# A change to a kernel

A Trainium2 kernel in Tile. Each change is traced through the code before it is run; then its result is given, and at the end why.

## The inputs

The reference program's inputs, by name, type and shape:

~~~text
L0_attn_resid: float32 [4, 512, 512]
L0_attn_Wq: float32 [512, 512]
L0_attn_Wk: float32 [512, 128]
L0_attn_Wv: float32 [512, 128]
L0_attn_Wo: float32 [512, 512]
L0_ffn_W_gate: float32 [1376, 512]
L0_ffn_W_up: float32 [1376, 512]
L0_ffn_W_down: float32 [512, 1376]
~~~

## The kernel

This version passes the check below.

~~~python
import math
from collections import deque
from contextlib import ExitStack
import numpy as np
import concourse.bass as bass
import concourse.tile as tile
from concourse import mybir
from concourse.bass import ts
from concourse.masks import make_identity
from concourse._compat import with_exitstack
F32 = mybir.dt.float32
AF = mybir.ActivationFunctionType
ALU = mybir.AluOpType
PSUM = bass.MemoryType.PSUM
B, T, D = 4, 512, 512
NH, NKV, DH = 32, 8, 16
FF = 1376
P = 128
NT = T // P
NK = D // P
NF = (FF + P - 1) // P
EPS = 1e-5
MASKED = -1e30
BIG = 3.0e38
HEAD_ROWS = np.array(
    [
        (4 * (4 * t + r) + 2 * u + hf) * DH + d
        for t in range(2)
        for u in range(2)
        for r in range(4)
        for hf in range(2)
        for d in range(DH)
    ]
)
KEY_ROWS = np.array([(4 * t + r) * DH + d for r in range(4) for t in range(2) for d in range(DH)])
ROTATE = [16 * hf + (d + 8) % 16 for hf in range(2) for d in range(DH)]
SWAP = [(d + 16) % 32 for d in range(32)]
GROUPS = [(b, m, hf) for b in range(B) for m in range(4) for hf in range(2)]
def rope_table():
    f = np.float32
    idx = np.arange(0, DH, 2, dtype=f) / f(DH)
    freq = f(1.0 / (2.0 * math.pi)) * np.power(f(500000.0), -idx)
    factor, lo, hi, length = f(32.0), f(1.0), f(4.0), f(1024.0)
    scaled = np.where(freq < lo / length, freq / factor, freq)
    smooth = np.clip((length * freq - lo) / (hi - lo), f(0.0), f(1.0))
    mixed = (f(1.0) - smooth) * (freq / factor) + smooth * freq
    freq = np.where((freq >= lo / length) & (freq <= hi / length), mixed, scaled).astype(f)
    phase = f(2.0 * math.pi) * np.arange(T, dtype=f)[None, :] * freq[:, None]
    cos, sin = np.cos(phase), np.sin(phase)
    row = np.arange(P)
    d = row % DH
    sign = np.where(d < DH // 2, -1.0, 1.0).astype(f)[:, None]
    first = (row % 32 < DH).astype(f)[:, None]
    ones = [(row % 32 == at).astype(f)[:, None] for at in (16, 0)]
    return np.concatenate([cos[d % 8], sin[d % 8] * sign, first, f(1.0) - first, *ones], axis=1).astype(f)
@with_exitstack
def preln_block_kernel(
    ctx: ExitStack,
    tc: tile.TileContext,
    x: bass.AP,
    wq: bass.AP,
    wk: bass.AP,
    wv: bass.AP,
    wo: bass.AP,
    wg: bass.AP,
    wu: bass.AP,
    wd: bass.AP,
    rope: bass.AP,
    out: bass.AP,
):
    nc = tc.nc
    const = ctx.enter_context(tc.tile_pool(name="const", bufs=1))
    work = ctx.enter_context(tc.tile_pool(name="work", bufs=1))
    small = ctx.enter_context(tc.tile_pool(name="small", bufs=4))
    ps_sc = ctx.enter_context(tc.tile_pool(name="ps_sc", bufs=1, space=PSUM))
    ps_av = ctx.enter_context(tc.tile_pool(name="ps_av", bufs=1, space=PSUM))
    ps_mm = ctx.enter_context(tc.tile_pool(name="ps_mm", bufs=3, space=PSUM))
    dram = ctx.enter_context(tc.tile_pool(name="dram", bufs=1, space=bass.MemoryType.DRAM))
    ctx.enter_context(tc.manual_schedule())
    ident = const.tile([P, P], F32, name="ident")
    make_identity(nc, ident)
    neghalf = const.tile([P, 1], F32, name="neghalf")
    nc.gpsimd.memset(neghalf, -0.5)
    mask = const.tile([P, T], F32, name="mask")
    nc.gpsimd.memset(mask, 0.0)
    nc.gpsimd.affine_select(
        out=mask[:, T - P :],
        in_=mask[:, T - P :],
        compare_op=ALU.is_ge,
        fill=MASKED,
        base=0,
        pattern=[[-1, P]],
        channel_multiplier=1,
    )
    shared = const.tile([P, 3, 2, NK, P], F32, name="shared")
    flat = shared.rearrange("p a b k m -> p (a b k m)")
    wq_sb = flat[:, : NK * D].rearrange("p (k m) -> p k m", k=NK)
    wk_sb, wv_sb = shared[:, 2, 0, :, :], shared[:, 2, 1, :, :]
    wo_sb = const.tile([P, NK, D], F32, name="wo_sb")
    wd_sb = const.tile([P, NF, D], F32, name="wd_sb")
    rope_sb = const.tile([P, 2 * T + 4], F32, name="rope_sb")
    cos, sin = rope_sb[:, 0:T], rope_sb[:, T : 2 * T]
    first, second, one16, one0 = (rope_sb[:, 2 * T + n : 2 * T + n + 1] for n in range(4))
    halves = (first, second)
    low = [const.tile([P, NT, P], F32, name=f"low{hf}") for hf in range(2)]
    homes = [const.tile([P, NF, T], F32, name=f"home{n}") for n in range(3)] + [wd_sb]
    spill = dram.tile([P, NF, T], F32, name="spill")
    def values(n):
        return homes[n][:, 8:11, :].rearrange("p a c -> p (a c)").rearrange("p (j g d) -> p j g d", j=NT, g=NKV)
    cx = [const.tile([P, T], F32, name=f"cx{m}") for m in range(4)]
    e0 = const.tile([P, 4, T], F32, name="e0")
    e1 = const.tile([P, 4, T], F32, name="e1")
    e2 = const.tile([P, 4, 2 * P], F32, name="e2")
    xnTs = {"": const.tile([P, NK, T], F32, name="xnT")}
    xnTs[1] = homes[3][:, :NK, :]
    def xnT_of(b):
        return xnTs.get(b, xnTs[""])
    pairs = [ps_sc.tile([P, 2, T], F32, name=f"sc{n}") for n in range(2)]
    sc = [pairs[r // 2][:, r % 2, :] for r in range(4)]
    av = ps_av.tile([P, T], F32, name="av")
    def load_w(t, src):
        nc.sync.dma_start(out=t, in_=src.rearrange("(k p) m -> p k m", p=P))
    full = deque()
    thin = [True]
    def bank():
        while len(full) > 1:
            full.popleft()()
        return ps_mm.tile([P, T], F32, tag="mm", name="mm")
    xr = {}
    def load_xr(b, i):
        t = work.tile([P, D], F32, tag="xr", name="xr", bufs=6)
        nc.sync.dma_start(out=t, in_=x[b, ts(i, P), :])
        xr[b, i] = t
    def statistics(src):
        st = small.tile([P, 6], F32, tag="st", name="st")
        mv = small.tile([P, 2], F32, tag="mv", name="mv")
        rstd = small.tile([P, 1], F32, tag="rstd", name="rstd")
        nc.vector.bn_stats(st, src)
        nc.vector.bn_aggr(mv, st)
        nc.vector.tensor_scalar(rstd, mv[:, 1:2], EPS, None, ALU.add)
        nc.gpsimd.tensor_tensor(rstd, rstd, neghalf, ALU.pow)
        return src, mv, rstd
    def normalised(dst, found):
        src, mv, rstd = found
        nc.vector.tensor_scalar(dst, src, mv[:, 0:1], rstd, ALU.subtract, ALU.mult)
    aside, later, later_act = deque(), deque(), deque()
    def do(queue, n=1):
        for _ in range(min(n, len(queue))):
            queue.popleft()()
    def transposed(xn, i, xnT):
        pt = bank()
        for k in range(NK):
            nc.tensor.transpose(pt[:, ts(k, P)], xn[:, ts(k, P)], ident)
        src = pt.rearrange("p (k q) -> p k q", k=NK)
        if i % 2 and not thin[0]:
            nc.vector.tensor_copy(xnT[:, :, ts(i, P)], src)
        else:
            nc.scalar.copy(xnT[:, :, ts(i, P)], src)
    def halved(products, finish):
        made = {}
        def one():
            made["ps"] = bank()
            for step in products[: len(products) // 2]:
                step(made["ps"])
        def two():
            for step in products[len(products) // 2 :]:
                step(made["ps"])
            if thin[0]:
                full.append(lambda: finish(made["ps"]))
            else:
                finish(made["ps"])
        return one, two
    def projected(w, m, xnT, finish):
        def product(ps, k):
            nc.tensor.matmul(ps, lhsT=w[:, k, ts(m, P)], rhs=xnT[:, k, :], start=k == 0, stop=k == NK - 1)
        one, two = halved([lambda ps, k=k: product(ps, k) for k in range(NK)], finish)
        return (1.72, one), (1.72, two)
    def rotated(ps, dst, engine=nc.gpsimd):
        rot = work.tile([P, T], F32, tag="rot", name="rot", bufs=4)
        nc.vector.stream_shuffle(rot, ps, ROTATE)
        engine.tensor_tensor(rot, rot, sin, ALU.mult)
        nc.vector.tensor_tensor(dst, ps, cos, ALU.mult)
        engine.tensor_tensor(dst, dst, rot, ALU.add)
    def projections(b, n, early=False):
        home, xa, found, xn = homes[n], {}, {}, {}
        xnT = xnT_of(b)
        def load(i):
            if early:
                xa[i] = xr[b, i]
            else:
                xa[i] = work.tile([P, D], F32, tag="xa", name="xa", bufs=4)
                nc.sync.dma_start(out=xa[i], in_=x[b, ts(i, P), :])
        def norm(i):
            if i < NT:
                found[i] = statistics(xa[i])
            if i > 0:
                xn[i - 1] = work.tile([P, D], F32, tag="xa", name="xa", bufs=4) if early else xa[i - 1]
                normalised(xn[i - 1], found[i - 1])
        def keys():
            def finish(ps):
                kr = work.tile([P, T], F32, tag="rot", name="kr", bufs=4)
                rotated(ps, kr, nc.vector if early else nc.gpsimd)
                def spread():
                    ks = work.tile([P, T], F32, tag="rot", name="ks", bufs=4)
                    nc.vector.stream_shuffle(ks, kr, SWAP)
                    for t, hf, src in ((0, 0, kr), (1, 1, kr), (0, 1, ks), (1, 0, ks)):
                        nc.gpsimd.tensor_scalar(
                            home[:, 4 + 2 * t + hf, :], src, halves[hf], (one16, one0)[hf], ALU.mult, ALU.add
                        )
                if early:
                    spread()
                else:
                    aside.appendleft(spread)
            return projected(wk_sb, 0, xnT, finish)
        def vals():
            def product(ps, i, k):
                nc.tensor.matmul(
                    ps[:, ts(i, P)],
                    lhsT=xnT[:, k, ts(i, P)],
                    rhs=wv_sb[:, k, :],
                    start=k == 0,
                    stop=k == NK - 1,
                )
            def finish(ps):
                nc.scalar.copy(
                    values(n)[:, :, :, DH : 2 * DH].rearrange("p i g d -> p (i g) d"),
                    ps.rearrange("p (a d) -> p a d", d=DH),
                )
            steps = [lambda ps, i=i, k=k: product(ps, i, k) for i in range(NT) for k in range(NK)]
            one, two = halved(steps, finish)
            return (1.8, one), (1.8, two)
        def queries(m):
            engine = nc.vector if early and m == 0 else nc.gpsimd
            return projected(wq_sb, m, xnT, lambda ps: rotated(ps, home[:, m, :], engine))
        def begin():
            for i in range(NT):
                load(i)
            for i in range(NT + 1):
                aside.append(lambda i=i: norm(i))
        def tail(i):
            while i not in xn:
                do(aside)
            transposed(xn[i], i, xnT)
        turned = [(0.45, lambda i=i: tail(i)) for i in range(NT)]
        rest = [*keys(), *queries(0), *vals()]
        for m in range(1, 4):
            rest += queries(m)
        return (0.0, begin), turned, rest
    def attended(b):
        found, xn = {}, {}
        def norm(i):
            if i < NT:
                found[i] = statistics(xr[b, i])
            if i > 0:
                xn[i - 1] = work.tile([P, D], F32, tag="xa", name="xn", bufs=4)
                normalised(xn[i - 1], found[i - 1])
        def outp(i):
            def product(ps, m):
                nc.tensor.matmul(ps, lhsT=cx[m][:, ts(i, P)], rhs=wo_sb[:, m, :], start=m == 0, stop=m == 3)
            def finish(ps):
                nc.vector.tensor_tensor(xr[b, i], ps, xr[b, i], ALU.add)
                aside.append(lambda: norm(i))
                if i == NT - 1:
                    aside.append(lambda: norm(NT))
            one, two = halved([lambda ps, m=m: product(ps, m) for m in range(4)], finish)
            return (1.72, one), (1.72, two)
        def tail(i):
            while i not in xn:
                do(aside)
            transposed(xn[i], i, xnTs[""])
        def begin():
            if (b, 0) not in xr:
                for i in range(NT):
                    load_xr(b, i)
        first = [(0.0, begin), *(step for i in range(NT) for step in outp(i))]
        return first, [(0.45, lambda i=i: tail(i)) for i in range(NT)]
    wgu = {}
    def load_f(c):
        if c >= B * NF or c in wgu:
            return
        f = c % NF
        n = min(P, FF - f * P)
        t = shared[:, c % 3, :, :, :]
        for a, w in enumerate((wg, wu)):
            load_w(t[:, a, :, :n], w[:, f * P : f * P + n])
        wgu[c] = t
    def hidden(b, n):
        gs = {}
        def half(f, a):
            c = b * NF + f
            m = min(P, FF - f * P)
            def product(ps, k):
                if a == 0 and k == 0:
                    load_f(c + 2)
                nc.tensor.matmul(
                    ps[:m, :], lhsT=wgu[c][:, a, k, :m], rhs=xnTs[""][:, k, :], start=k == 0, stop=k == NK - 1
                )
            def finish(ps):
                if a == 0:
                    gs[f] = work.tile([P, T], F32, tag="g", name="g", bufs=2)
                    nc.scalar.activation(gs[f][:m, :], ps[:m, :], AF.Tanh, scale=0.5)
                    nc.vector.scalar_tensor_tensor(gs[f][:m, :], gs[f][:m, :], 1.0, ps[:m, :], ALU.add, ALU.mult)
                else:
                    nc.vector.tensor_tensor(homes[n][:m, f, :], ps[:m, :], gs[f][:m, :], ALU.mult)
            one, two = halved([lambda ps, k=k: product(ps, k) for k in range(NK)], finish)
            return (1.72, one), (1.72, two)
        return [step for f in range(NF) for a in range(2) for step in half(f, a)]
    def down(b, n, tiles=range(NT)):
        py = {}
        def part(i, lo, hi):
            if lo == 0:
                py[i] = bank()
            for f in range(lo, hi):
                m = min(P, FF - f * P)
                nc.tensor.matmul(
                    py[i], lhsT=homes[n][:m, f, ts(i, P)], rhs=wd_sb[:m, f, :], start=f == 0, stop=f == NF - 1
                )
            if hi == NF:
                nc.vector.scalar_tensor_tensor(xr[b, i], py[i], 0.5, xr[b, i], ALU.mult, ALU.add)
                nc.sync.dma_start(out=out[b, ts(i, P), :], in_=xr[b, i])
        for i in tiles:
            for lo, hi in ((0, 2), (2, 4), (4, 6), (6, 8), (8, NF)):
                yield 0.858 * (hi - lo), lambda i=i, lo=lo, hi=hi: part(i, lo, hi)
    qa = {}
    def masked(g):
        if g >= len(GROUPS):
            return
        b, m, hf = GROUPS[g]
        qa[g] = work.tile([P, T], F32, tag="qa", name="qa", bufs=2)
        nc.gpsimd.tensor_scalar(qa[g], homes[HOME[b]][:, m, :], halves[hf], 1.0, ALU.mult, ALU.mult)
    def keys_of(g):
        b, m, hf = GROUPS[g]
        return homes[HOME[b]][:, 4 + 2 * (m // 2) + hf, :]
    def scores(g, at):
        if g >= len(GROUPS):
            return
        k = keys_of(g)
        for i, c in at:
            for r in range(4):
                rows = slice(32 * r, 32 * r + 32)
                n = P * (i + 1)
                nc.tensor.matmul(
                    sc[r][:, c : c + n], lhsT=qa[g][rows, ts(i, P)], rhs=k[rows, :n], start=True, stop=True
                )
    def greatest(g, at, lo, hi):
        if g >= len(GROUPS):
            return
        hf = GROUPS[g][2]
        copy = work.tile([P, 2, T], F32, tag="copy", name="copy", bufs=2)
        nc.scalar.copy(copy[:, :, lo:hi], pairs[1][:, :, lo:hi])
        def maxima(pair, src):
            for i, c in at:
                n = P * (i + 1)
                for r in range(2):
                    junk = work.tile([P, T], F32, tag="junk", name="junk")
                    row = 32 * (2 * pair + r) + 16 * (1 - hf)
                    nc.vector.tensor_tensor_reduce(
                        out=junk[:, :n],
                        in0=src[:, r, c : c + n],
                        in1=mask[:, T - n :],
                        scale=-1.0,
                        scalar=BIG,
                        op0=ALU.add,
                        op1=ALU.min,
                        accum_out=low[hf][:, i, row : row + 1],
                    )
        maxima(0, pairs[0])
        if lo == 0:
            do(full, len(full))
        maxima(1, copy)
        do(full, len(full))
    def lowered(g):
        if g >= len(GROUPS):
            return
        pt = bank()
        for i in range(NT):
            nc.tensor.transpose(pt[:, ts(i, P)], low[GROUPS[g][2]][:, i, :], ident)
        nc.vector.tensor_tensor(qa[g], qa[g], pt, ALU.add)
    def lowered_scores(g, at):
        k = keys_of(g)
        for j, c in at:
            for r in range(4):
                rows = slice(32 * r, 32 * r + 32)
                nc.tensor.matmul(
                    sc[r][:, c : c + T - P * j], lhsT=k[rows, ts(j, P)], rhs=qa[g][rows, P * j :], start=True, stop=True
                )
    def probabilities(at, e, width):
        for n in (1, 0):
            nc.scalar.activation(
                e[:, 2 * n : 2 * n + 2, :], pairs[n][:, :, :width], AF.Exp, scale=1.0 / math.sqrt(DH)
            )
        for j, c in at:
            nc.gpsimd.affine_select(
                out=e[:, :, c : c + P],
                in_=e[:, :, c : c + P],
                compare_op=ALU.is_ge,
                fill=0.0,
                base=0,
                pattern=[[0, 4], [1, P]],
                channel_multiplier=-1,
            )
    us = {}
    def averages(g):
        b, m, hf = GROUPS[g]
        v = values(HOME[b])
        for j, e, c in ((0, e0, 0), (1, e1, 0), (3, e1, 3 * P), (2, e2, 0)):
            n = T - P * j
            for r in range(4):
                nc.tensor.matmul(
                    av[32 * r : 32 * r + 32, P * j :],
                    lhsT=v[:, j, 4 * (m // 2) + r, DH * (1 - hf) : DH * (3 - hf)],
                    rhs=e[:, r, c : c + n],
                    start=j == 0,
                    stop=j == 2,
                )
        def low_half():
            us[m] = work.tile([P, T], F32, tag="us", name="us")
            nc.scalar.mul(cx[m], av, first)
            nc.scalar.mul(us[m], av, second)
        def high_half():
            nc.vector.scalar_tensor_tensor(cx[m], av, second, cx[m], ALU.mult, ALU.add)
            nc.vector.scalar_tensor_tensor(us[m], av, first, us[m], ALU.mult, ALU.add)
        def inverse():
            us[m, "r"] = work.tile([P, T], F32, tag="inv", name="inv")
            nc.vector.stream_shuffle(us[m, "r"], us[m], SWAP)
        def reciprocal(n):
            r = us[m, "r"][:, ts(n, 2 * P)]
            nc.vector.reciprocal(r, r)
            nc.gpsimd.tensor_tensor(cx[m][:, ts(n, 2 * P)], cx[m][:, ts(n, 2 * P)], r, ALU.mult)
        if hf == 0:
            later_act.append(low_half)
        else:
            later.append(lambda: (high_half(), inverse()))
            later.append(lambda: reciprocal(0))
            later.append(lambda: reciprocal(1))
    HOME = {0: 0, 1: 1, 2: 2, 3: 1}
    def load_columns(t, src, lo, hi):
        nc.sync.dma_start(out=t[:, :, lo:hi], in_=src[:, lo:hi].rearrange("(k p) m -> p k m", p=P))
    for i in range(NT):
        load_xr(0, i)
    load_w(wk_sb, wk)
    nc.sync.dma_start(out=rope_sb, in_=rope)
    load_columns(wq_sb, wq, 0, P)
    (begin1, turned1, rest1), (begin2, turned2, rest2), (begin3, turned3, rest3) = (
        projections(b, b) for b in range(1, B)
    )
    begin, turned, start = projections(0, 0, early=True)
    begin[1]()
    do(aside, len(aside))
    begin1[1]()
    load_w(wv_sb, wv)
    load_columns(wq_sb, wq, P, D)
    load_w(wo_sb, wo)
    for t in low:
        nc.gpsimd.memset(t, 0.0)
    nc.gpsimd.memset(values(0), 1.0)
    thin[0] = False
    for cost, step in turned:
        step()
    for cost, step in start[:1]:
        step()
    do(aside, len(aside))
    for n in range(1, 4):
        nc.gpsimd.memset(values(n), 1.0)
    for cost, step in start[1:4]:
        step()
    masked(0)
    for cost, step in start[4:6]:
        step()
    rounds = (((3, 0),), 0, T), (((2, 0), (0, 3 * P)), 0, T), (((1, 2 * P),), 2 * P, T)
    thin[0] = True
    for at, steps in zip(rounds, ([*start[6:8]], [*start[8:10]], [*turned1, *rest1[:2]])):
        scores(0, at[0])
        greatest(0, *at)
        for cost, step in steps:
            step()
    masked(1)
    lowered(0)
    for cost, step in start[10:]:
        step()
    def fill(steps, upto, done):
        while steps and done + steps[0][0] / 2 <= upto:
            cost, step = steps.popleft()
            step()
            done += cost
        return done
    def slot(b, steps):
        steps = deque(steps)
        total = sum(cost for cost, _ in steps)
        shares = [0.17, 0.15, 0.17, 0.17, 0.17, 0.17] if b == 0 else [0.19, 0.17, 0.19, 0.2, 0.25]
        done, part, n = 0.0, 0.0, 0
        thin[0] = b == 0
        def gap():
            nonlocal done, part, n
            part += shares[n % len(shares)]
            n += 1
            done = fill(steps, total * part / 8, done)
        for g in range(8 * b, 8 * b + 8):
            if g % 8 == 7:
                do(aside, len(aside))
            lowered_scores(g, ((0, 0),))
            probabilities(((0, 0),), e0, T)
            do(later)
            if not thin[0]:
                do(aside)
            gap()
            at, lo, hi = rounds[0]
            scores(g + 1, at)
            greatest(g + 1, at, lo, hi)
            do(aside)
            gap()
            lowered_scores(g, ((1, 0), (3, 3 * P)))
            probabilities(((1, 0), (3, 3 * P)), e1, T)
            do(later_act)
            do(later)
            if not thin[0]:
                do(aside)
            gap()
            at, lo, hi = rounds[1]
            scores(g + 1, at)
            greatest(g + 1, at, lo, hi)
            if thin[0]:
                do(aside)
            gap()
            at, lo, hi = rounds[2]
            lowered_scores(g, ((2, 0),))
            scores(g + 1, at)
            greatest(g + 1, at, lo, hi)
            probabilities(((2, 0),), e2, 2 * P)
            masked(g + 2)
            gap()
            if thin[0]:
                averages(g)
                lowered(g + 1)
                do(aside)
                gap()
            else:
                lowered(g + 1)
                averages(g)
        thin[0] = False
        do(full, len(full))
        for cost, step in steps:
            step()
        do(later, len(later))
    def after(step):
        return 0.0, step
    def spilled():
        nc.scalar.dma_start(out=spill, in_=homes[3])
    def load_down():
        whole = FF // P
        load_w(wd_sb[:, :whole, :], wd[: whole * P, :])
        nc.sync.dma_start(out=wd_sb[: FF - whole * P, whole, :], in_=wd[whole * P :, :])
    def restored():
        nc.scalar.dma_start(out=homes[1], in_=spill)
    slot(0, [begin2, *rest1[2:], *turned2, begin3, *rest2, *turned3, *rest3[:-4]])
    before, behind = attended(0)
    tiles = list(down(0, 0))
    cut = len(tiles) // 2
    firsts = after(lambda: (load_f(0), load_f(1)))
    layer = hidden(0, 0)
    slot(
        1,
        [
            *before,
            *rest3[-4:],
            firsts,
            *behind,
            *layer[:4],
            after(spilled),
            *layer[4:20],
            after(load_down),
            *layer[20:],
            *tiles[:cut],
        ],
    )
    before, behind = attended(1)
    tiles, others = list(down(1, 0)), tiles[cut:]
    slot(2, [after(restored), *before, *others, *behind, *hidden(1, 0), *tiles[:cut]])
    before, behind = attended(2)
    tiles, others = list(down(2, 2)), tiles[cut:]
    slot(3, [*before, *others, *behind, *hidden(2, 2), *tiles[:cut]])
    before, behind = attended(3)
    for cost, step in [*before, *tiles[cut:], *behind, *hidden(3, 0), *down(3, 0)]:
        step()
        do(aside)
def kernel(**inputs):
    import concourse.bacc as _bacc
    from concourse.bass_utils import run_bass_kernel_spmd as _run
    a = {name: np.asarray(v) for name, v in inputs.items()}
    arrays = {
        "x": a["L0_attn_resid"],
        "wq": a["L0_attn_Wq"][:, HEAD_ROWS],
        "wk": a["L0_attn_Wk"][:, KEY_ROWS],
        "wv": a["L0_attn_Wv"],
        "wo": a["L0_attn_Wo"][HEAD_ROWS, :],
        "wg": a["L0_ffn_W_gate"].T,
        "wu": a["L0_ffn_W_up"].T,
        "wd": a["L0_ffn_W_down"].T,
        "rope": rope_table(),
    }
    nc = _bacc.Bacc("TRN2", target_bir_lowering=False, num_devices=1)
    sent, args = {}, []
    for name, v in arrays.items():
        v = np.ascontiguousarray(v)
        sent[f"in_{name}"] = v
        args.append(nc.dram_tensor(f"in_{name}", v.shape, mybir.dt.from_np(v.dtype), kind="ExternalInput").ap())
    args.append(nc.dram_tensor("out_0", (B, T, D), F32, kind="ExternalOutput").ap())
    with tile.TileContext(nc) as tc:
        preln_block_kernel(tc, *args)
    r = _run(nc, [sent], core_ids=[0])
    return r.results[0]["out_0"]
~~~

## The check

Each version is built for the chip and then run in the instruction-level simulator with its race detector on. The run must end, and the outputs must be finite and agree with the reference within bounds. A version can fail by a data race, a semaphore race, a deadlock, NaN or inf, wrong values, a read of memory that it has not written, or a refusal by the build. The simulator fills memory that was never written with NaN and refuses most reads of bytes that still belong to an earlier tile. Tile gives a tile its slot at its first write; tiles of one tag take their slots in the order in which the code first writes them, while other ready work may be reordered; a deadlock over slots is found when the kernel is built. The race detector takes semaphore waits and drains, with what follows from them, as order. Queue order serves between TensorE's matmuls and transposes, except in the row-tile case below; on another engine it does not order a compute instruction's write after an earlier compute instruction's read, whatever the distance. It also counts as data races, when nothing orders them, two engines on one PSUM bank and 32-partition quadrant, reads included; two matmuls from different row tiles of one tiling mode into one bank and quadrant; and two Pool instructions in which different Q7 cores both read or both write the same 16 partitions, the cores being counted from each operand's start partition. A wait on an engine's compute instruction covers its earlier compute instructions. Most reads of SBUF or PSUM bytes last written under another tensor's name are refused, padding included.

## Change 1, to the kernel above

~~~diff
--- before.py
+++ after.py
@@ -102,7 +102,8 @@
     cos, sin = rope_sb[:, 0:T], rope_sb[:, T : 2 * T]
     first, second, one16, one0 = (rope_sb[:, 2 * T + n : 2 * T + n + 1] for n in range(4))
     halves = (first, second)
-    low = [const.tile([P, NT, P], F32, name=f"low{hf}") for hf in range(2)]
+    low = [const.tile([P, 32], F32, name=f"low{n}") for n in range(3)]
+    lowest = [dram.tile([P, 32], F32, name=f"lowest{n}") for n in range(2)]
     homes = [const.tile([P, NF, T], F32, name=f"home{n}") for n in range(3)] + [wd_sb]
     spill = dram.tile([P, NF, T], F32, name="spill")
     def values(n):
@@ -116,7 +117,7 @@
     def xnT_of(b):
         return xnTs.get(b, xnTs[""])
     pairs = [ps_sc.tile([P, 2, T], F32, name=f"sc{n}") for n in range(2)]
-    sc = [pairs[r // 2][:, r % 2, :] for r in range(4)]
+    plain, less = pairs
     av = ps_av.tile([P, T], F32, name="av")
     def load_w(t, src):
         nc.sync.dma_start(out=t, in_=src.rearrange("(k p) m -> p k m", p=P))
@@ -326,79 +327,70 @@
         if g >= len(GROUPS):
             return
         b, m, hf = GROUPS[g]
-        qa[g] = work.tile([P, T], F32, tag="qa", name="qa", bufs=2)
+        qa[g] = work.tile([P, T], F32, tag="qa", name="qa", bufs=3)
         nc.gpsimd.tensor_scalar(qa[g], homes[HOME[b]][:, m, :], halves[hf], 1.0, ALU.mult, ALU.mult)
     def keys_of(g):
         b, m, hf = GROUPS[g]
         return homes[HOME[b]][:, 4 + 2 * (m // 2) + hf, :]
-    def scores(g, at):
+    def rows_of(r):
+        return slice(32 * r, 32 * r + 32)
+    def plain_score(g, r, i, dst):
+        k = keys_of(g)[rows_of(r), : P * (i + 1)]
+        nc.tensor.matmul(dst, lhsT=qa[g][rows_of(r), ts(i, P)], rhs=k, start=True, stop=True)
+    def less_score(g, r, j, dst):
+        k = keys_of(g)[rows_of(r), ts(j, P)]
+        nc.tensor.matmul(dst, lhsT=k, rhs=qa[g][rows_of(r), P * j :], start=True, stop=True)
+    def both_scores(h, g, visit):
+        for c, i, j, heads in visit:
+            if h < len(GROUPS):
+                for r in heads:
+                    plain_score(h, r, i, plain[:, r % 2, c : c + P * (i + 1)])
+            for r in (2, 3) if heads[0] == 0 else (0, 1):
+                less_score(g, r, j, less[:, r % 2, c : c + T - P * j])
+    def greatest(g, r, i, src):
+        n = P * (i + 1)
+        junk = work.tile([P, T], F32, tag="junk", name="junk")
+        nc.vector.tensor_tensor_reduce(
+            out=junk[:, :n],
+            in0=src,
+            in1=mask[:, T - n :],
+            scale=-1.0,
+            scalar=BIG,
+            op0=ALU.add,
+            op1=ALU.min,
+            accum_out=low[g % 3][:, NT * r + i : NT * r + i + 1],
+        )
+    def all_greatest(h, visit):
+        if h < len(GROUPS):
+            for c, i, j, heads in visit:
+                for r in heads:
+                    greatest(h, r, i, plain[:, r % 2, c : c + P * (i + 1)])
+        do(full, len(full))
+    def turned_round(g):
         if g >= len(GROUPS):
             return
-        k = keys_of(g)
-        for i, c in at:
-            for r in range(4):
-                rows = slice(32 * r, 32 * r + 32)
-                n = P * (i + 1)
-                nc.tensor.matmul(
-                    sc[r][:, c : c + n], lhsT=qa[g][rows, ts(i, P)], rhs=k[rows, :n], start=True, stop=True
-                )
-    def greatest(g, at, lo, hi):
+        t = small.tile([P, 32], F32, tag="turned", name="turned", bufs=2)
+        nc.vector.transpose(t, low[g % 3])
+        nc.sync.dma_start(out=lowest[g % 2], in_=t)
+    def laid_out(g):
         if g >= len(GROUPS):
             return
-        hf = GROUPS[g][2]
-        copy = work.tile([P, 2, T], F32, tag="copy", name="copy", bufs=2)
-        nc.scalar.copy(copy[:, :, lo:hi], pairs[1][:, :, lo:hi])
-        def maxima(pair, src):
-            for i, c in at:
-                n = P * (i + 1)
-                for r in range(2):
-                    junk = work.tile([P, T], F32, tag="junk", name="junk")
-                    row = 32 * (2 * pair + r) + 16 * (1 - hf)
-                    nc.vector.tensor_tensor_reduce(
-                        out=junk[:, :n],
-                        in0=src[:, r, c : c + n],
-                        in1=mask[:, T - n :],
-                        scale=-1.0,
-                        scalar=BIG,
-                        op0=ALU.add,
-                        op1=ALU.min,
-                        accum_out=low[hf][:, i, row : row + 1],
-                    )
-        maxima(0, pairs[0])
-        if lo == 0:
-            do(full, len(full))
-        maxima(1, copy)
-        do(full, len(full))
-    def lowered(g):
-        if g >= len(GROUPS):
-            return
-        pt = bank()
+        rows = qa[g].rearrange("(r s) (i a q) -> r s i a q", r=4, i=NT, a=4)[:, 16 * (1 - GROUPS[g][2])]
+        src = lowest[g % 2].rearrange("(a u r i) q -> u i r a q", a=4, u=2, r=4)[0]
         for i in range(NT):
-            nc.tensor.transpose(pt[:, ts(i, P)], low[GROUPS[g][2]][:, i, :], ident)
-        nc.vector.tensor_tensor(qa[g], qa[g], pt, ALU.add)
-    def lowered_scores(g, at):
-        k = keys_of(g)
-        for j, c in at:
-            for r in range(4):
-                rows = slice(32 * r, 32 * r + 32)
-                nc.tensor.matmul(
-                    sc[r][:, c : c + T - P * j], lhsT=k[rows, ts(j, P)], rhs=qa[g][rows, P * j :], start=True, stop=True
-                )
-    def probabilities(at, e, width):
-        for n in (1, 0):
-            nc.scalar.activation(
-                e[:, 2 * n : 2 * n + 2, :], pairs[n][:, :, :width], AF.Exp, scale=1.0 / math.sqrt(DH)
-            )
-        for j, c in at:
-            nc.gpsimd.affine_select(
-                out=e[:, :, c : c + P],
-                in_=e[:, :, c : c + P],
-                compare_op=ALU.is_ge,
-                fill=0.0,
-                base=0,
-                pattern=[[0, 4], [1, P]],
-                channel_multiplier=-1,
-            )
+            nc.sync.dma_start(out=rows[:, i], in_=src[i])
+    def exponentials(dst, src):
+        nc.scalar.activation(dst, src, AF.Exp, scale=1.0 / math.sqrt(DH))
+    def causal(e, c):
+        nc.gpsimd.affine_select(
+            out=e[:, :, c : c + P],
+            in_=e[:, :, c : c + P],
+            compare_op=ALU.is_ge,
+            fill=0.0,
+            base=0,
+            pattern=[[0, 4], [1, P]],
+            channel_multiplier=-1,
+        )
     us = {}
     def averages(g):
         b, m, hf = GROUPS[g]
@@ -460,23 +452,41 @@
     for cost, step in start[:1]:
         step()
     do(aside, len(aside))
-    for n in range(1, 4):
-        nc.gpsimd.memset(values(n), 1.0)
     for cost, step in start[1:4]:
         step()
     masked(0)
+    for n in range(1, 4):
+        nc.gpsimd.memset(values(n), 1.0)
     for cost, step in start[4:6]:
         step()
-    rounds = (((3, 0),), 0, T), (((2, 0), (0, 3 * P)), 0, T), (((1, 2 * P),), 2 * P, T)
+    low_heads, high_heads = (0, 1), (2, 3)
+    visits = (
+        ((0, 3, 0, low_heads),),
+        ((0, 3, 0, high_heads),),
+        ((0, 2, 1, low_heads), (3 * P, 0, 3, low_heads)),
+        ((0, 2, 1, high_heads), (3 * P, 0, 3, high_heads)),
+        ((0, 1, 2, high_heads), (2 * P, 1, 2, low_heads)),
+    )
     thin[0] = True
-    for at, steps in zip(rounds, ([*start[6:8]], [*start[8:10]], [*turned1, *rest1[:2]])):
-        scores(0, at[0])
-        greatest(0, *at)
-        for cost, step in steps:
-            step()
-    masked(1)
-    lowered(0)
-    for cost, step in start[10:]:
+    opening = deque([*start[6:], *turned1, *rest1[:4]])
+    for h in range(2):
+        masked(h)
+        for n in (0, 2, 4):
+            for c, i, j, _ in visits[n][:2] if n < 4 else visits[n][:1]:
+                for r in range(4):
+                    plain_score(h, r, i, pairs[r // 2][:, r % 2, c : c + P * (i + 1)])
+            for c, i, j, _ in visits[n][:2] if n < 4 else visits[n][:1]:
+                for r in range(4):
+                    greatest(h, r, i, pairs[r // 2][:, r % 2, c : c + P * (i + 1)])
+            do(full, len(full))
+            for _ in range(3 if len(opening) > 4 else 2):
+                if opening:
+                    opening.popleft()[1]()
+        turned_round(h)
+        if h == 0:
+            laid_out(0)
+    masked(2)
+    for cost, step in opening:
         step()
     def fill(steps, upto, done):
         while steps and done + steps[0][0] / 2 <= upto:
@@ -487,56 +497,45 @@
     def slot(b, steps):
         steps = deque(steps)
         total = sum(cost for cost, _ in steps)
-        shares = [0.17, 0.15, 0.17, 0.17, 0.17, 0.17] if b == 0 else [0.19, 0.17, 0.19, 0.2, 0.25]
-        done, part, n = 0.0, 0.0, 0
+        done, part = 0.0, 0.0
+        groups = range(8 * b, 8 * b + 8)
         thin[0] = b == 0
         def gap():
-            nonlocal done, part, n
-            part += shares[n % len(shares)]
-            n += 1
-            done = fill(steps, total * part / 8, done)
-        for g in range(8 * b, 8 * b + 8):
+            nonlocal done, part
+            part += total / 40
+            done = fill(steps, part, done)
+        for g in groups:
+            h = g + 2
             if g % 8 == 7:
                 do(aside, len(aside))
-            lowered_scores(g, ((0, 0),))
-            probabilities(((0, 0),), e0, T)
-            do(later)
-            if not thin[0]:
-                do(aside)
-            gap()
-            at, lo, hi = rounds[0]
-            scores(g + 1, at)
-            greatest(g + 1, at, lo, hi)
-            do(aside)
-            gap()
-            lowered_scores(g, ((1, 0), (3, 3 * P)))
-            probabilities(((1, 0), (3, 3 * P)), e1, T)
-            do(later_act)
-            do(later)
-            if not thin[0]:
-                do(aside)
-            gap()
-            at, lo, hi = rounds[1]
-            scores(g + 1, at)
-            greatest(g + 1, at, lo, hi)
-            if thin[0]:
-                do(aside)
-            gap()
-            at, lo, hi = rounds[2]
-            lowered_scores(g, ((2, 0),))
-            scores(g + 1, at)
-            greatest(g + 1, at, lo, hi)
-            probabilities(((2, 0),), e2, 2 * P)
-            masked(g + 2)
-            gap()
-            if thin[0]:
-                averages(g)
-                lowered(g + 1)
-                do(aside)
+            laid_out(g + 1)
+            for n, visit in enumerate(visits):
+                both_scores(h, g, visit)
+                if n == 4:
+                    exponentials(
+                        e2.rearrange("p (h r) c -> p r h c", h=2), less.rearrange("p r (h c) -> p r h c", h=2)
+                    )
+                    causal(e2, 0)
+                    masked(g + 3)
+                else:
+                    heads = slice(0, 2) if n % 2 else slice(2, 4)
+                    exponentials((e0, e0, e1, e1)[n][:, heads, :], less)
+                if n == 1:
+                    causal(e0, 0)
+                if n == 3:
+                    causal(e1, 0)
+                    causal(e1, 3 * P)
+                all_greatest(h, visit)
+                if n == 4:
+                    turned_round(h)
+                if n == 2:
+                    do(later_act)
+                if n in (0, 1, 3):
+                    do(later)
+                if n in (0, 2, 4) or not thin[0]:
+                    do(aside)
                 gap()
-            else:
-                lowered(g + 1)
-                averages(g)
+            averages(g)
         thin[0] = False
         do(full, len(full))
         for cost, step in steps:
@@ -544,6 +543,8 @@
         do(later, len(later))
     def after(step):
         return 0.0, step
+    def woven(before, others, behind):
+        return [before[0], *others[:2], *before[1:], *others[2:-1], *behind, others[-1]]
     def spilled():
         nc.scalar.dma_start(out=spill, in_=homes[3])
     def load_down():
@@ -552,7 +553,7 @@
         nc.sync.dma_start(out=wd_sb[: FF - whole * P, whole, :], in_=wd[whole * P :, :])
     def restored():
         nc.scalar.dma_start(out=homes[1], in_=spill)
-    slot(0, [begin2, *rest1[2:], *turned2, begin3, *rest2, *turned3, *rest3[:-4]])
+    slot(0, [begin2, *rest1[4:], *turned2, begin3, *rest2, *turned3, *rest3[:-4]])
     before, behind = attended(0)
     tiles = list(down(0, 0))
     cut = len(tiles) // 2
@@ -561,8 +562,10 @@
     slot(
         1,
         [
-            *before,
-            *rest3[-4:],
+            before[0],
+            *rest3[-4:-2],
+            *before[1:],
+            *rest3[-2:],
             firsts,
             *behind,
             *layer[:4],
@@ -575,12 +578,12 @@
     )
     before, behind = attended(1)
     tiles, others = list(down(1, 0)), tiles[cut:]
-    slot(2, [after(restored), *before, *others, *behind, *hidden(1, 0), *tiles[:cut]])
+    slot(2, [after(restored), *woven(before, others, behind), *hidden(1, 0), *tiles[:cut]])
     before, behind = attended(2)
     tiles, others = list(down(2, 2)), tiles[cut:]
-    slot(3, [*before, *others, *behind, *hidden(2, 2), *tiles[:cut]])
+    slot(3, [*woven(before, others, behind), *hidden(2, 2), *tiles[:cut]])
     before, behind = attended(3)
-    for cost, step in [*before, *tiles[cut:], *behind, *hidden(3, 0), *down(3, 0)]:
+    for cost, step in [*woven(before, tiles[cut:], behind), *hidden(3, 0), *down(3, 0)]:
         step()
         do(aside)
 def kernel(**inputs):
~~~

### Trace

1. Hunks in order.
 - `low` becomes three [128, 32] tiles. `lowest`, two DRAM tiles [128, 32], is new.
 - `sc` (one bank per head) becomes `plain, less = pairs`, two banks each.
 - `qa` goes from 2 to 3 buffers. `scores`, `lowered_scores`, `lowered` and `probabilities` give way to `plain_score`, `less_score`, `both_scores`, `turned_round`, `laid_out`, `exponentials` and `causal`. Tag `copy` goes and tag `turned` (2 buffers) arrives.
 - The memset of `values(1..3)` moves behind `masked(0)`.
 - `visits` replaces `rounds`, and the opening now scores groups 0 and 1.
 - `slot` works two groups ahead with five visits per group.
 - `woven` interleaves `outp`, `down` and the transposes. Slot 1's list is reordered.

2. `low` and `turned`. Does `nc.vector.transpose(t, low[g % 3])` read columns 16..31, which `accum_out=low[g % 3][:, NT * r + i : ...]` never writes (its largest column is 4*3+3 = 15)? The kept lines `for t in low: nc.gpsimd.memset(t, 0.0)` fill all 32 columns of all three tiles beforehand. The read is of written memory.

3. `laid_out` indices. The 32x32 block transpose puts low[32a+q, c] at t[32a+c, q], with c = 4r+i. The source view `(a u r i) q` has 4*2*4*4 = 128 rows, and u=0 selects c < 16. The destination is partition 32r + 16*(1-hf), column 128i + 32a + q, which is the old `row` and the right query. `masked` leaves that row zero, so overwriting equals the old add. On the SBUF side the partition comes from dim 0 alone (step 32 rows), so the DMA form is legal. The values agree.

4. Lifetime of `qa`. In trip g the readers are qa[g] (`less_score`) and qa[g+2] (`plain_score`), with `laid_out(g+1)` writing qa[g+1]. `masked(g + 3)` stands after visit 4's matmuls, the last readers of qa[g], so three slots suffice. For g=0 the opening makes 0, 1 and 2. For g=29 and later `masked` returns early.

5. Readiness of the next batch. Keys of group 8 are read at g=6. For b=1 they come from `rest1[:2]`, inside `opening` (`rest1[:4]`), and `spread` goes to `aside`, which drains over slot 0's visits 0, 2 and 4. Batches 2 and 3 are projected in slot 0 except `rest3[-4:]`, which slot 1 runs before `spilled`. `restored` is emitted in slot 2's first filling gap, ahead of `masked(24)` at g=21. Nothing is read early here.

6. Visit coverage. Plain tiles: i=3 low, i=3 high, i=2 and 0 low, i=2 and 0 high, i=1 high and low; all 16 pairs occur. Less tiles: j=0 for heads 2,3 then 0,1; j=1 and 3 likewise; j=2 for heads 0,1 at column 0 and 2,3 at column 256. For e2, `p (h r) c -> p r h c` against `p r (h c) -> p r h c` maps column half h to heads 2h and 2h+1. This matches.

7. PSUM banks of one group's matmuls. Head r reads partitions 32r..32r+31 (K=32), so r selects the row tile; M=128 covers all four quadrants. In the opening, `pairs[r // 2][:, r % 2, ...]` still gives each row tile its own bank. In visit 0, plain takes r=0 in bank 0 and r=1 in bank 1, while less takes r=2 and r=3 in its own two banks. Visit 2 adds columns 384..511 with the same r per bank. Within visits 0 to 3 each bank sees one row tile.

8. Between visits. Plain bank 0 goes from r=0 (visit 0) to r=2 (visit 1). `all_greatest` reads the first scores on VectorE in between, and the overwriting matmul has to wait for that read, which itself waited for the earlier matmul. On `less` the `exponentials` read does the same. That order is by semaphore.

9. Visit 4 is `((0, 1, 2, high_heads), (2 * P, 1, 2, low_heads))`. Trip 1 emits plain r=2 to plain bank 0 columns 0..255, r=3 to bank 1, then less r=0 to less bank 0 columns 0..255, r=1 to bank 1. Trip 2 emits plain r=0 to plain bank 0 columns 256..511, r=1 to bank 1, then less r=2 and r=3 to the less banks, columns 256..511. So plain bank 0 gets row tile 64 and then row tile 0, and less bank 0 gets row tile 0 and then row tile 64, over the same quadrants.

10. Does anything order those pairs? The readers, `exponentials(e2...)` and `all_greatest`, come only after both trips. The columns are disjoint, so there is no reader or overwrite between the pair. The intervening TensorE instructions are the other heads' matmuls; any wait they carry is for readers of visit 3, which precede trip 1. Queue order is all that remains, and between row tiles it does not serve. The Trainium skill's PSUM page states that two TensorE writes from different row tiles of one tiling mode into one bank and quadrant raise a collision. Tile gives two TensorE instructions queue order only. The suspicion stands, from g=0 on; even where `h` runs out (g=30, 31) the less half still does it.

11. `woven`. `others[:2]` opens `py` of a down tile, then `before[1:]` takes four further `mm` banks before its third part; `others[-1]` also follows four transposes. With 3 buffers, would strict rotation give the third newcomer the slot of the open `py` and deadlock? Slots come from a free pool at first write, and each `outp` bank is released by its own `finish`, so the other two slots can serve. Whether the pool ever rotates strictly is not shown; a deadlock is possible but unsupported.

12. Operands and space. `tensor_tensor_reduce` takes one PSUM input (`plain`) and `mask` from SBUF. The block transpose and DMAs touch SBUF and DRAM only. `low` shrinks and `copy` goes, against one more `qa`, so space falls.

13. Ranking. The row-tile conflict in visit 4 is present on every schedule, since neither `both_scores` nor Tile puts a wait between its two trips. The slot question of step 11 would be met earlier, at the build, but depends on an allocator behaviour that the text does not support. The forecast is a data race on the banks of `plain` and `less`.

Verdict before the run: it fails with a data race (chance of passing: 9 in 100).

### Result

The version failed with a data race.

~~~text
PsumBankConflict: PSUM bank conflict (core 0): PE WRITE(sc0_110) and the earlier PE WRITE(sc0_110) both use PSUM bank 0, partitions 0-31, and nothing orders them: the earlier instruction is PE instruction #151 and engine PE is only synchronized with PE instructions through #148. PSUM collision: two Tensor Engine matmuls from different row tiles (stationary operands at SBUF partitions 64 and 0, tiling mode 32x128) write the same PSUM bank quadrant (partitions 0-127 and 0-127) without ordering. The PE array runs different row tiles of one tiling mode concurrently; on trn2 this is NRT error 1004 (PSUM_COLLISION) at 4 or more fp32 columns per matmul and silently wrong sums at 1-2 columns.
Prior Instruction I-569 :  PE Matmult wait:S[DVE_49]>=103 out=[dt.float32@sc0_110_set:[[1024, 128], [1, 256]]] in=[dt.float32@home0_98_set+362496:[[5632, 32], [1, 256]], dt.float32@qa_466_set+32896:[[512, 32], [1, 128]]] start_tensor_calc=True stop_tensor_calc=True tile_size=(32, 128) tile_position=(64, 0) 
Current Instruction I-573 :  PE Matmult out=[dt.float32@sc0_110_set+256:[[1024, 128], [1, 256]]] in=[dt.float32@home0_98_set+2048:[[5632, 32], [1, 256]], dt.float32@qa_466_set+128:[[512, 32], [1, 128]]] start_tensor_calc=True stop_tensor_calc=True tile_size=(32, 128) tile_position=(0, 0) 
~~~

## Trying a fix

Steps 9 and 10 found this fault: PE #151 (I-569), row tile 64, and I-573, row tile 0, are the `plain` writes of `r=2` and `r=0` to `sc0_110` bank 0 in `visits[4]`; PE is synchronized only through #148. The `less` pair repeats it.

~~~diff
--- before.py
+++ after.py
@@ -341,11 +341,14 @@
         k = keys_of(g)[rows_of(r), ts(j, P)]
         nc.tensor.matmul(dst, lhsT=k, rhs=qa[g][rows_of(r), P * j :], start=True, stop=True)
+    def sides(c):
+        return (less, plain) if c == 2 * P else (plain, less)
     def both_scores(h, g, visit):
         for c, i, j, heads in visit:
+            upper, lower = sides(c)
             if h < len(GROUPS):
                 for r in heads:
-                    plain_score(h, r, i, plain[:, r % 2, c : c + P * (i + 1)])
+                    plain_score(h, r, i, upper[:, r % 2, c : c + P * (i + 1)])
             for r in (2, 3) if heads[0] == 0 else (0, 1):
-                less_score(g, r, j, less[:, r % 2, c : c + T - P * j])
+                less_score(g, r, j, lower[:, r % 2, c : c + T - P * j])
     def greatest(g, r, i, src):
         n = P * (i + 1)
@@ -365,5 +368,5 @@
             for c, i, j, heads in visit:
                 for r in heads:
-                    greatest(h, r, i, plain[:, r % 2, c : c + P * (i + 1)])
+                    greatest(h, r, i, sides(c)[0][:, r % 2, c : c + P * (i + 1)])
         do(full, len(full))
     def turned_round(g):
@@ -466,5 +469,5 @@
         ((0, 2, 1, low_heads), (3 * P, 0, 3, low_heads)),
         ((0, 2, 1, high_heads), (3 * P, 0, 3, high_heads)),
-        ((0, 1, 2, high_heads), (2 * P, 1, 2, low_heads)),
+        ((0, 1, 2, low_heads), (2 * P, 1, 2, high_heads)),
     )
     thin[0] = True
@@ -513,7 +516,6 @@
                 both_scores(h, g, visit)
                 if n == 4:
-                    exponentials(
-                        e2.rearrange("p (h r) c -> p r h c", h=2), less.rearrange("p r (h c) -> p r h c", h=2)
-                    )
+                    exponentials(e2[:, 2:4, :], less[:, :, : 2 * P])
+                    exponentials(e2[:, 0:2, :], plain[:, :, 2 * P :])
                     causal(e2, 0)
                     masked(g + 3)
~~~

In the last visit each of the four banks now holds both 256-column products of one head, so one row tile per bank, and queue order suffices. The bank's change from head 2 to head 0 after visit 3 rests on VectorE's reads, as between visits 2 and 3. New risk: ScalarE and VectorE read one bank's two halves, which Tile serializes. Later batches, unreached so far, may hide another fault; that risk looks small. Chance of passing: 86 in 100.

The patched version passed the check.

The run confirms the regrouping in the simulator; the patched version was not run on a chip. It cures the fault, the unnamed `less` pair included: all matmuls of one bank in the last visit share a row tile. It gives up the separation of ScalarE on `less` from VectorE on `plain` there. "both 256-column products of one head" fails at g=30 and 31, where `h` has run out and only the `less_score` product is written.

## Why change 1 failed

Matmuls from different row tiles of one tiling mode may not write one bank and quadrant unordered, by the message and the Trainium skill's PSUM page. In the original kernel `sc = [pairs[r // 2][:, r % 2, :] for r in range(4)]` gave each row tile its own bank. The kernel after change 1 would fail on a chip too: at 256 fp32 columns the page and the message give error 1004.

The trace in hindsight. Steps 9 and 10 are the deciding steps, and they hold. Recounted: largest `low` column 15, source rows 128, `masked` returning early from g=29, `h` running out at g=30.

Step 11 left a slot deadlock open, resting on unprinted allocator behaviour. The run got past the build, and the patched version keeps `woven` unchanged and passes, so that doubt is settled: no deadlock. The `less` half of step 9 follows from the same code, but no run reported it as a named pair.

To carry over. When matmuls of different row tiles are repacked into shared PSUM banks, list the row tile of each write per bank and quadrant. Two different row tiles of one tiling mode there need a wait or an explicit drain that orders the later matmul after the earlier one, such as the wait of an overwriting matmul for a read of the earlier result; disjoint columns alone do not order them.
